# A change to a kernel

A Trainium2 kernel in Tile for eight cores. Each change is traced through the code before it is run; then its result is given, and at the end why.

## The inputs

The reference program's inputs, by name, type and shape, before any split over the cores:

~~~text
x: bfloat16 [2, 256, 56, 56]
L0_conv_w_g: bfloat16 [8, 16, 256]
L0_conv_b_g: bfloat16 [8, 16]
L0_conv_w_theta: bfloat16 [8, 16, 256]
L0_conv_b_theta: bfloat16 [8, 16]
L0_conv_w_phi: bfloat16 [8, 16, 256]
L0_conv_b_phi: bfloat16 [8, 16]
L0_conv_w_out: bfloat16 [256, 128]
L0_conv_b_out: bfloat16 [256]
L0_conv_gamma: bfloat16 [256]
L0_conv_beta: bfloat16 [256]
L0_conv_running_mean: bfloat16 [256]
L0_conv_running_var: bfloat16 [256]
L1_attn_W_attn: bfloat16 [256, 768]
L1_attn_W_proj: bfloat16 [256, 256]
L1_ffn_gate_w: bfloat16 [256, 8]
L1_ffn_gate_b: bfloat16 [8]
L1_ffn_W1: bfloat16 [8, 256, 512]
L1_ffn_b1: bfloat16 [8, 512]
L1_ffn_W2: bfloat16 [8, 512, 256]
L1_ffn_b2: bfloat16 [8, 256]
~~~

## The kernel

This version passes the check below.

~~~python
from contextlib import ExitStack
import concourse.bass as bass
from concourse import mybir, masks
BF = mybir.dt.bfloat16
F32 = mybir.dt.float32
I32 = mybir.dt.int32
ACT = mybir.ActivationFunctionType
ALU = mybir.AluOpType
AX = mybir.AxisListType
R8 = [list(range(8))]
N = 3136
NC = 1568
NR = 196
NT = 392
QB = 392
NE = 8
def input_shard_spec():
    return {}
def kernel(tc, ins, outs):
    nc = tc.nc
    out = outs[0]
    with ExitStack() as es:
        cst = es.enter_context(tc.sbuf_pool(name="cst", bufs=1))
        wk = es.enter_context(tc.sbuf_pool(name="wk", bufs=2))
        pS = es.enter_context(tc.psum_pool(name="pS", bufs=3))
        pA = es.enter_context(tc.psum_pool(name="pA", bufs=1))
        def misc(shape, dt=F32):
            return pS.tile(shape, dt, name="m", tag="S")
        def wide():
            return pS.tile([128, 2, 512], F32, name="S", tag="S")
        ident = cst.tile([128, 128], BF, name="ident")
        masks.make_identity(nc, ident[:])
        warm = cst.tile([128, 512], BF, name="warm")
        nc.vector.memset(warm[:], 0.0)
        ones = cst.tile([128, 128], BF, name="ones")
        nc.vector.memset(ones[:], 1.0 / 256)
        one = cst.tile([98, 128], BF, name="one")
        nc.vector.memset(one[:], 1.0)
        e5 = cst.tile([128, 1], F32, name="e5")
        nc.vector.memset(e5[:], 1e-5)
        rows = cst.tile([44, 128], BF, name="rows")
        nc.vector.memset(rows[:], 0.0)
        pid_sp = nc.sync.partition_id()
        pid_act = nc.scalar.partition_id()
        nat = {}
        for nm in ("phi", "g", "theta"):
            nat[nm] = cst.tile([128, 257], BF, name="n_" + nm)
        nc.sync.dma_start(out=nat["phi"][:, 0:256], in_=ins["L0_conv_w_phi"].rearrange("g d c -> (g d) c"))
        nc.scalar.dma_start(out=nat["g"][:, 0:256], in_=ins["L0_conv_w_g"].rearrange("g d c -> (g d) c"))
        brow = cst.tile([98, 256], BF, name="brow")
        for j, nm in enumerate(("phi", "g")):
            (nc.sync, nc.scalar)[j].dma_start(out=brow[:, 128 * j:128 * j + 128],
                              in_=ins["L0_conv_b_" + nm].rearrange("g d -> (g d)").unsqueeze(0).to_broadcast([98, 128]))
        x_sb = cst.tile([128, 2, 2, NT], BF, name="x_sb")
        xv = ins["x"].rearrange("b (k p) h w -> p k b (h w)", p=128)
        for c in range(2):
            for k in range(2):
                eng, pid = ((nc.sync, pid_sp), (nc.scalar, pid_act))[k]
                eng.dma_start(out=x_sb[:, c, k].rearrange("p (b t) -> p b t", b=2),
                              in_=xv[:, k, :, bass.ds(pid * NR + NC * c, NR)])
        nc.scalar.preload_act_table_set("natural_log_exp_and_others")
        nc.sync.dma_start(out=nat["theta"][:, 0:256], in_=ins["L0_conv_w_theta"].rearrange("g d c -> (g d) c"))
        wout = cst.tile([128, 2, 128], BF, name="wout")
        nc.sync.dma_start(out=wout[:], in_=ins["L0_conv_w_out"].rearrange("(k p) d -> p k d", p=128))
        vecs = ["L0_conv_b_out", "L0_conv_gamma", "L0_conv_beta", "L0_conv_running_mean", "L0_conv_running_var"]
        for i, nm in enumerate(vecs):
            nc.gpsimd.dma_start(out=rows[2 * i:2 * i + 2, :], in_=ins[nm].rearrange("(k p) -> k p", p=128))
        nc.gpsimd.dma_start(out=rows[10:11, :], in_=ins["L0_conv_b_theta"].rearrange("g d -> (g d)").unsqueeze(0))
        nc.gpsimd.dma_start(out=rows[12:44, :], in_=ins["L1_ffn_b1"].rearrange("e (c p) -> (e c) p", p=128))
        wat = cst.tile([128, 2, 768], BF, name="wat")
        nc.sync.dma_start(out=wat[:], in_=ins["L1_attn_W_attn"].rearrange("(k p) n -> p k n", p=128))
        wpr = cst.tile([64, 4, 256], BF, name="wpr")
        nc.sync.dma_start(out=wpr[:], in_=ins["L1_attn_W_proj"].rearrange("(h d) n -> d h n", d=64))
        gw = cst.tile([128, 2, 8], BF, name="gw")
        gb = cst.tile([98, 8], BF, name="gb")
        b2 = cst.tile([8, 256], BF, name="b2")
        nc.sync.dma_start(out=b2[:], in_=ins["L1_ffn_b2"][:, :])
        W1 = cst.tile([128, NE, 2, 512], BF, name="W1")
        W2 = cst.tile([128, NE, 4, 256], BF, name="W2")
        bd = cst.tile([128, 128], BF, name="bd")
        nc.gpsimd.memset(bd[:], 1.0)
        bdv = bd[:].rearrange("p (g d) -> p g d", d=16)
        nc.gpsimd.affine_select(out=bdv, in_=bdv, pattern=[[-16, 8], [0, 16]], base=0, channel_multiplier=1,
                                compare_op=ALU.is_ge, fill=0.0)
        nc.gpsimd.affine_select(out=bdv, in_=bdv, pattern=[[16, 8], [0, 16]], base=15, channel_multiplier=-1,
                                compare_op=ALU.is_ge, fill=0.0)
        Va = cst.tile([128, 25, 128], BF, name="Va")
        nc.gpsimd.memset(Va[:, :, 64:128], 1.0)
        tie = cst.tile([98, 8], F32, name="tie")
        for e in range(NE):
            nc.vector.memset(tie[:, e:e + 1], -1e-6 * e)
        wt = misc([128, 512])
        for i in range(8):
            nc.tensor.matmul(wt[:], lhsT=warm[:, 0:128], rhs=warm[:], start=True, stop=True)
        WT = cst.tile([128, 2, 256], BF, name="WT")
        for k in range(2):
            for j, nm in enumerate(("phi", "g")):
                pt = misc([128, 128], BF)
                nc.tensor.transpose(pt[:], nat[nm][:, 128 * k:128 * k + 128], ident[:])
                nc.vector.tensor_copy(WT[:, k, 128 * j:128 * j + 128], pt[:])
        Mc = cst.tile([128, 2, 16], F32, name="Mc")
        pg = cst.tile([98, 2, 2, 2, 256], BF, name="pg")
        for c in range(2):
            for b in range(2):
                pp = wide()
                for t in range(2):
                    o = NR * b + 98 * t
                    for k in range(2):
                        nc.tensor.matmul(pp[0:98, t, 0:256], lhsT=x_sb[:, c, k, o:o + 98], rhs=WT[:, k],
                                         start=(k == 0), stop=(k == 1))
                nc.vector.tensor_add(pg[:, b, c], pp[0:98, :, 0:256], brow[:].unsqueeze(1).to_broadcast([98, 2, 256]))
        for b in range(2):
            pm = misc([128, 128])
            for t in range(4):
                nc.tensor.matmul(pm[:], lhsT=pg[:, b, t // 2, t % 2, 0:128], rhs=pg[:, b, t // 2, t % 2, 128:256],
                                 start=(t == 0), stop=(t == 3))
            mm = wk.tile([128, 128], F32, name="mm")
            nc.vector.tensor_mul(mm[:], pm[:], bd[:])
            nc.vector.reduce_sum(Mc[:, b], mm[:].rearrange("p (g d) -> p d g", d=16), axis=AX.X)
        Mall = cst.tile([128, 8, 32], F32, name="Mall")
        with tc.collective(replica_groups=R8, shared_outs=[Mall[:]], sems=1) as cc:
            inc = cc.remote_dma_broadcast_einops(Mall[:], Mc[:].rearrange("p b d -> p (b d)"), remote_sem=cc.sems[0],
                                                 repeat="R p f -> S p R f")
            cc.wait_inc(cc.sems[0], inc, acquire=[Mall[:]])
        pt = misc([128, 44], BF)
        nc.tensor.transpose(pt[:], rows[:], ident[0:44, 0:44])
        cols = cst.tile([128, 44], F32, name="cols")
        nc.vector.tensor_copy(cols[:], pt[:])
        bout, gam, bet, rm, rv = (cols[:, 2 * i:2 * i + 2] for i in range(5))
        b1T = cols[:, 12:44]
        nc.vector.tensor_copy(nat["theta"][:, 256:257], cols[:, 10:11])
        inv = cst.tile([128, 2], F32, name="inv")
        nc.scalar.activation(inv[:], rv, ACT.Ln, bias=e5[:])
        nc.scalar.activation(inv[:], inv[:], ACT.Exp, scale=-0.5)
        nc.vector.tensor_mul(inv[:], inv[:], gam)
        cb = cst.tile([128, 2], F32, name="cb")
        nc.vector.tensor_sub(cb[:], bout, rm)
        nc.vector.tensor_mul(cb[:], cb[:], inv[:])
        nc.vector.tensor_add(cb[:], cb[:], bet)
        woT = cst.tile([128, 256], BF, name="woT")
        for k in range(2):
            nc.vector.tensor_scalar_mul(wout[:, k], wout[:, k], inv[:, k:k + 1])
            pt = misc([128, 128], BF)
            nc.tensor.transpose(pt[:], wout[:, k], ident[:])
            nc.vector.tensor_copy(woT[:, 128 * k:128 * k + 128], pt[:])
        wac = cst.tile([128, 2, 768], BF, name="wac")
        cen = cst.tile([128, 2, 128], BF, name="cen")
        nc.vector.tensor_sub(cen[:, 0], ident[:], ones[:])
        nc.vector.tensor_scalar_mul(cen[:, 1], ones[:], -1.0)
        for o in range(2):
            pw = wide()
            for s, w in ((0, 512), (1, 256)):
                for k in range(2):
                    nc.tensor.matmul(pw[:, s, 0:w], lhsT=cen[:, (o + k) % 2], rhs=wat[:, k, 512 * s:512 * s + w],
                                     start=(k == 0), stop=(k == 1))
            nc.scalar.copy(wac[:, o, 0:512].rearrange("p (h s d) -> p s h d", s=2, d=64),
                           pw[:, 0].rearrange("p (s h d) -> p s h d", s=2, d=64))
            nc.scalar.copy(wac[:, o, 512:768], pw[:, 1, 0:256])
        Ms = cst.tile([128, 32], F32, name="Ms")
        nc.vector.reduce_sum(Ms[:], Mall[:].rearrange("p r f -> p f r"), axis=AX.X)
        AT, bz, T1 = [], [], []
        for b in range(2):
            Mbd = wk.tile([128, 8, 16], BF, name="Mbd")
            nc.vector.scalar_tensor_tensor(out=Mbd[:], in0=bdv, scalar=1.0 / N,
                                           in1=Ms[:, 16 * b:16 * b + 16].unsqueeze(1).to_broadcast([128, 8, 16]),
                                           op0=ALU.mult, op1=ALU.mult)
            p1 = misc([128, 257])
            nc.tensor.matmul(p1[:], lhsT=Mbd[:].rearrange("p g d -> p (g d)"), rhs=nat["theta"][:], start=True, stop=True)
            T1.append(wk.tile([128, 257], BF, name="T1"))
            (nc.scalar.copy, nc.vector.tensor_copy)[b](T1[b][:], p1[:])
        for b in range(2):
            p2 = wide()
            at = wk.tile([128, 2, 256], BF, name="AT")
            for k in range(2):
                nc.tensor.matmul(p2[:, k, 0:256], lhsT=T1[b][:, 128 * k:128 * k + 128], rhs=woT[:], start=True, stop=True)
                (nc.scalar.copy, nc.vector.tensor_copy)[k](at[:, k], p2[:, k, 0:256])
            pb = misc([128, 2])
            for k in range(2):
                nc.tensor.matmul(pb[:, k:k + 1], lhsT=woT[:, 128 * k:128 * k + 128], rhs=T1[b][:, 256:257],
                                 start=True, stop=True)
            bb = wk.tile([128, 2], F32, name="bz")
            nc.vector.tensor_add(bb[:], pb[:], cb[:])
            AT.append(at)
            bz.append(bb)
        z = cst.tile([128, 2, 2, NT], BF, name="z")
        qk = cst.tile([128, 2, 8, NR], BF, name="qk")
        vT = cst.tile([64, 2, 8, NR], BF, name="vT")
        kq = cst.tile([128, N], BF, name="kq")
        qkf = qk[:].rearrange("p c r t -> p (c r t)")
        vTf = vT[:].rearrange("p c r t -> p (c r t)")
        def moments(src):
            sq = wk.tile([128, 2, NT], BF, name="sq")
            nc.vector.tensor_mul(sq[:], src, src)
            return sq
        def head(c):
            for o in range(2):
                pz = misc([128, NT])
                for b in range(2):
                    for k in range(2):
                        nc.tensor.matmul(pz[:, NR * b:NR * b + NR], lhsT=AT[b][:, k, 128 * o:128 * o + 128],
                                         rhs=x_sb[:, c, k, NR * b:NR * b + NR], start=(k == 0), stop=False)
                    nc.tensor.matmul(pz[:, NR * b:NR * b + NR], lhsT=ident[:], rhs=x_sb[:, c, o, NR * b:NR * b + NR],
                                     start=False, stop=True)
                for b in range(2):
                    bs = slice(NR * b, NR * b + NR)
                    nc.scalar.activation(z[:, c, o, bs], pz[:, bs], ACT.Relu, bias=bz[b][:, o:o + 1])
            yield
            sq = moments(z[:, c])
            pm = wide()
            for k in range(2):
                nc.tensor.matmul(pm[:, 0, 0:NT], lhsT=ones[:], rhs=z[:, c, k], start=(k == 0), stop=(k == 1))
            for k in range(2):
                nc.tensor.matmul(pm[:, 1, 0:NT], lhsT=ones[:], rhs=sq[:, k], start=(k == 0), stop=(k == 1))
            yield
            m2 = wk.tile([128, NT], F32, name="m2", bufs=1)
            nc.scalar.activation(m2[:], pm[:, 0, 0:NT], ACT.Square)
            va = wk.tile([128, NT], F32, name="va", bufs=1)
            nc.vector.tensor_sub(va[:], pm[:, 1, 0:NT], m2[:])
            nc.vector.tensor_scalar_max(va[:], va[:], 0.0)
            nc.scalar.activation(va[:], va[:], ACT.Ln, bias=e5[:])
            rs = wk.tile([128, NT], (BF, F32)[c], name="rs%d" % c, bufs=1)
            nc.scalar.activation(rs[:], va[:], ACT.Exp, scale=-0.5)
            yield
            qk_o = wk.tile([128, 8, NR], BF, name="qk_o")
            v_o = wk.tile([64, 8, NR], BF, name="v_o")
            qk_ov = qk_o[:].rearrange("p (b h) t -> p h b t", b=2)
            v_ov = v_o[:].rearrange("p (b h) t -> p h b t", b=2)
            rsv = rs[:].rearrange("p (b t) -> p b t", b=2)
            if c == 0:
                raw = wk.tile([128, 4, NT], BF, name="raw", bufs=1)
                raw2 = wk.tile([64, 4, NT], BF, name="raw2", bufs=1)
            for h in range(4):
                pq = [misc([128, NT]), pA.tile([128, NT], F32, name="a", tag="a%d" % (h % 2))][(h % 2) if c == 0 else 0]
                for k in range(2):
                    nc.tensor.matmul(pq[:], lhsT=wac[:, k, 128 * h:128 * h + 128], rhs=z[:, c, k], start=(k == 0), stop=(k == 1))
                if c == 0:
                    nc.scalar.copy(raw[:, h], pq[:])
                else:
                    nc.vector.tensor_mul(qk_ov[:, h], pq[:].rearrange("p (b t) -> p b t", b=2), rsv)
                    yield
            for h2 in range(2):
                pv = misc([128, NT])
                for k in range(2):
                    nc.tensor.matmul(pv[:], lhsT=wac[:, k, 512 + 128 * h2:640 + 128 * h2], rhs=z[:, c, k],
                                     start=(k == 0), stop=(k == 1))
                for u in range(2):
                    ps = slice(64 * u, 64 * u + 64)
                    if c == 0:
                        nc.vector.tensor_copy(raw2[:, 2 * h2 + u], pv[ps])
                    else:
                        nc.vector.tensor_mul(v_ov[:, 2 * h2 + u], pv[ps].rearrange("p (b t) -> p b t", b=2), rsv[ps])
                if c == 1:
                    yield
            if c == 0:
                for h in range(4):
                    nc.vector.tensor_mul(qk_ov[:, h], raw[:, h].rearrange("p (b t) -> p b t", b=2), rsv)
                for h in range(4):
                    (nc.gpsimd, nc.vector)[h % 2].tensor_mul(v_ov[:, h], raw2[:, h].rearrange("p (b t) -> p b t", b=2), rsv[0:64])
            with tc.collective(replica_groups=R8, shared_outs=[qk[:, c], vT[:, c]], sems=2) as cc:
                inc1 = cc.remote_dma_broadcast_einops(qk[:, c], qk_o[:], remote_sem=cc.sems[0],
                                                      rearrange="R p S f -> S p R f")
                inc2 = cc.remote_dma_broadcast_einops(vT[:, c], v_o[:], remote_sem=cc.sems[1],
                                                      rearrange="R p S f -> S p R f")
                cc.wait_inc(cc.sems[0], inc1, acquire=[qk[:, c]])
                cc.wait_inc(cc.sems[1], inc2, acquire=[vT[:, c]])
        def prep_kq(c):
            for i in range(4):
                sl = slice(NC * c + QB * i, NC * c + QB * i + QB)
                nc.vector.tensor_copy(kq[0:64, sl], qkf[64:128, sl])
                nc.vector.tensor_copy(kq[64:128, sl], qkf[0:64, sl])
        def prep_v(c):
            js = range(0, 13) if c == 0 else range(12, 25)
            end = NC * (c + 1)
            for j0 in range(js[0], js[-1] + 1, 8):
                nj = min(8, js[-1] + 1 - j0)
                pv = misc([128, 8, 64], BF)
                for j in range(j0, j0 + nj):
                    w = min(128, end - 128 * j)
                    nc.tensor.transpose(pv[0:w, j - j0, :], vTf[:, 128 * j:128 * j + w], ident[0:64, 0:64])
                full = nj if 128 * (j0 + nj) <= end else nj - 1
                nc.vector.tensor_copy(Va[:, j0:j0 + full, 0:64], pv[:, 0:full])
                if full < nj:
                    nc.vector.tensor_copy(Va[0:w, j, 0:64], pv[0:w, full])
                yield
        den = {}
        pend = []
        LAG = 3
        def flush(n):
            while len(pend) > n:
                pend.pop(0)()
        worst = cst.tile([128, 4], F32, name="worst")
        def row_max(i):
            mrow = wk.tile([1, QB], BF, name="mrow")
            for t in range(4):
                mx = wk.tile([98, 8], F32, name="mx")
                for kb in range(i + 1):
                    ps = misc([98, QB])
                    nc.tensor.matmul(ps[:], lhsT=qkf[0:64, QB * i + 98 * t:QB * i + 98 * t + 98],
                                     rhs=kq[0:64, QB * kb:QB * kb + QB], start=True, stop=True)
                    if kb < i:
                        nc.vector.reduce_max(mx[:, kb:kb + 1], ps[:], axis=AX.X)
                    else:
                        sd = wk.tile([98, QB], F32, name="d")
                        nc.vector.tensor_copy(sd[:], ps[:])
                        nc.gpsimd.affine_select(out=sd[:], in_=sd[:], pattern=[[-1, QB]], base=98 * t,
                                                channel_multiplier=1, compare_op=ALU.is_ge, fill=-3e38)
                        nc.vector.reduce_max(mx[:, kb:kb + 1], sd[:], axis=AX.X)
                m1 = wk.tile([98, 1], F32, name="m1")
                nc.vector.reduce_max(m1[:], mx[:, 0:i + 1], axis=AX.X)
                m2 = wk.tile([98, 1], BF, name="mneg")
                nc.vector.tensor_scalar_mul(m2[:], m1[:], -1.0)
                pt = misc([1, 98], BF)
                nc.tensor.transpose(pt[:], m2[:], ident[0:98, 0:98])
                nc.vector.tensor_copy(mrow[:, 98 * t:98 * t + 98], pt[:])
            return mrow
        def attend(i, y_o, hook=None, when=(), mrow=None):
            q0 = QB * i
            nk = (q0 + QB + 127) // 128
            diag = list(range(max(q0 // 128, 2), nk))
            order = [j for j in (0, 1) if j < nk] + diag + [j for j in range(2, nk) if j not in diag]
            st = dict(acc=None, cA=0, cB=0)
            def group(grp):
                S = wide()
                P = wk.tile([128, 2, QB], BF, name="P", bufs=5)
                lo = [max(0, 128 * j - q0) for j in grp]
                ws = [128 if j < nk - 1 else 32 * (1 + i // 4) for j in grp]
                for u, j in enumerate(grp):
                    side = u if mrow is None else 0
                    a, b = (qkf, kq) if side else (kq, qkf)
                    hs = slice(64 * side, 64 * side + 64)
                    nc.tensor.matmul(S[0:ws[u], u, lo[u]:QB], lhsT=a[hs, 128 * j:128 * j + ws[u]],
                                     rhs=b[hs, q0 + lo[u]:q0 + QB], start=True, stop=(mrow is None))
                    if mrow is not None:
                        nc.tensor.matmul(S[0:ws[u], u, lo[u]:QB], lhsT=one[0:1, 0:ws[u]], rhs=mrow[0:1, lo[u]:QB],
                                         start=False, stop=True)
                if max(lo) == 0 and min(ws) == 128:
                    nc.scalar.activation(P[:, 0:len(grp)], S[:, 0:len(grp), 0:QB], ACT.Exp, scale=0.125)
                else:
                    for u, j in enumerate(grp):
                        nc.scalar.activation(P[0:ws[u], u, lo[u]:], S[0:ws[u], u, lo[u]:QB], ACT.Exp, scale=0.125)
                for u, j in enumerate(grp):
                    w, c0, d1 = ws[u], lo[u], min(QB, 128 * j + 127 - q0)
                    if d1 > c0:
                        nc.gpsimd.affine_select(out=P[0:w, u, c0:d1], in_=P[0:w, u, c0:d1], pattern=[[1, d1 - c0]],
                                                base=q0 + c0 - 128 * j, channel_multiplier=-1,
                                                compare_op=ALU.is_ge, fill=0.0)
                def products():
                    if st["acc"] is None:
                        st["acc"] = [pA.tile([128, QB], F32, name="a", tag="a%d" % u) for u in range(2)]
                    acc = st["acc"]
                    for u, j in enumerate(grp):
                        w, c0 = ws[u], lo[u]
                        nc.tensor.matmul(acc[0][:, c0:], lhsT=Va[0:min(w, 64), j, :], rhs=P[0:min(w, 64), u, c0:],
                                         start=(st["cA"] == 0), stop=(st["cA"] == nk - 1), skip_group_check=True)
                        st["cA"] += 1
                        if w == 128:
                            nc.tensor.matmul(acc[1][:, c0:], lhsT=Va[64:128, j, :], rhs=P[64:128, u, c0:],
                                             start=(st["cB"] == 0), stop=(st["cB"] == nk - 2), skip_group_check=True)
                            st["cB"] += 1
                return products
            def finish():
                acc = st["acc"]
                u = i % 2
                tmp = wk.tile([128, QB], F32, name="tmp")
                nc.vector.tensor_copy(tmp[:], acc[0][:])
                if u == 0:
                    den["den"] = wk.tile([128, QB], F32, name="den")
                    den["num"] = []
                nc.vector.tensor_add(tmp[:], tmp[:], acc[1][:])
                nc.gpsimd.tensor_copy(den["den"][64 * u:64 * u + 64], tmp[64:128])
                den["num"].append(tmp)
                if u == 1:
                    den["rc"] = rc = wk.tile([128, QB], F32, name="rc")
                    den["last"] = normalise(dict(den))
            def normalise(den):
                rc = den["rc"]
                for v in range(4):
                    cs = slice(98 * v, 98 * v + 98)
                    nc.vector.reciprocal(rc[:, cs], den["den"][:, cs])
                    yield
                nc.vector.tensor_tensor_reduce(out=den["den"][:], in0=den["den"][:], in1=rc[:], scale=1.0, scalar=0.0, op0=ALU.add,
                                               op1=ALU.max, accum_out=worst[:, i // 2:i // 2 + 1])
                for v in range(2):
                    r = 2 * ((i - 1 + v) % 4)
                    eng = nc.vector if i == 7 or v == 1 else nc.gpsimd
                    eng.tensor_mul(y_o[:, r:r + 2, :], den["num"][v][0:64].rearrange("p (s t) -> p s t", s=2),
                                   rc[64 * v:64 * v + 64].rearrange("p (s t) -> p s t", s=2))
            for g0 in range(0, nk, 2):
                pv = group(order[g0:g0 + 2])
                last = g0 + 2 >= nk
                def run(pv=pv, last=last):
                    pv()
                    if last:
                        finish()
                pend.append(run)
                flush(LAG)
                for _ in range(when.count(g0 // 2) if when else 0):
                    next(hook, None)
        y = cst.tile([64, 2, 8, NR], BF, name="y")
        def send_y(c, y_o):
            with tc.collective(replica_groups=R8, shared_outs=[y[:, c]], sems=1) as cc:
                inc = cc.remote_dma_broadcast_einops(y[:, c], y_o[:], remote_sem=cc.sems[0],
                                                     rearrange="R p S f -> S p R f")
                cc.wait_inc(cc.sems[0], inc, acquire=[y[:, c]])
        t2 = cst.tile([128, 2, 2, NT], BF, name="t2")
        xn = cst.tile([128, 2, 2, NT], BF, name="xn")
        cwT = cst.tile([8, 2, NT], BF, name="cwT")
        cwd = [nc.dram_tensor("cwd%d" % c, [8, NT], BF) for c in range(2)]
        cwb = cst.tile([128, 2, 8, NT], BF, name="cwb")
        gwc = cst.tile([128, 2, 17], BF, name="gwc")
        def gate_weights():
            nc.vector.tensor_copy(gwc[:, :, 16], ones[:, 0:2])
            nc.vector.tensor_add(tie[:], tie[:], gb[:])
            for o in range(2):
                pg_ = misc([128, 8])
                for k in range(2):
                    nc.tensor.matmul(pg_[:], lhsT=cen[:, (o + k) % 2], rhs=gw[:, k], start=(k == 0), stop=(k == 1))
                nc.vector.tensor_copy(gwc[:, o, 0:8], pg_[:])
                nc.vector.tensor_sub(gwc[:, o, 8:16], pg_[:], gwc[:, o, 0:8])
        def rsqrt(v, shape):
            yv = wk.tile(shape, F32, name="nw")
            t = wk.tile(shape, F32, name="nt")
            nc.vector.tensor_single_scalar(yv[:].bitcast(I32), v[:].bitcast(I32), 1, op=ALU.arith_shift_right)
            nc.vector.tensor_scalar(out=yv[:].bitcast(I32), in0=yv[:].bitcast(I32), scalar1=-1.0, scalar2=float(0x5f3759df),
                                    op0=ALU.mult, op1=ALU.add)
            for _ in range(3):
                nc.vector.tensor_mul(t[:], yv[:], yv[:])
                nc.vector.scalar_tensor_tensor(out=t[:], in0=t[:], scalar=-0.5, in1=v[:], op0=ALU.mult, op1=ALU.mult)
                nc.vector.scalar_tensor_tensor(out=yv[:], in0=t[:], scalar=1.5, in1=yv[:], op0=ALU.add, op1=ALU.mult)
            return yv
        def post(c):
            pz = wide()
            for o in range(2):
                for h in range(4):
                    nc.tensor.matmul(pz[:, o, 0:NT].rearrange("p (b t) -> p b t", b=2), lhsT=wpr[:, h, 128 * o:128 * o + 128],
                                     rhs=y[:, c, h:h + 5:4, :], start=(h == 0), stop=(h == 3))
                nc.vector.tensor_add(t2[:, c, o], pz[:, o, 0:NT], z[:, c, o])
            sq = moments(t2[:, c])
            yield
            pl = misc([98, 4, 18])
            for t in range(4):
                ts = slice(98 * t, 98 * t + 98)
                for k in range(2):
                    nc.tensor.matmul(pl[:, t, 0:17], lhsT=t2[:, c, k, ts], rhs=gwc[:, k], start=(k == 0), stop=(k == 1))
                for k in range(2):
                    nc.tensor.matmul(pl[:, t, 17:18], lhsT=sq[:, k, ts], rhs=ones[:, 0:1], start=(k == 0), stop=(k == 1))
            st = wk.tile([98, 4, 18], F32, name="st")
            nc.vector.tensor_copy(st[:], pl[:])
            va = wk.tile([98, 4], F32, name="var")
            nc.vector.tensor_mul(va[:], st[:, :, 16], st[:, :, 16])
            nc.vector.tensor_sub(va[:], st[:, :, 17], va[:])
            nc.vector.tensor_scalar(out=va[:], in0=va[:], scalar1=0.0, scalar2=1e-5, op0=ALU.max, op1=ALU.add)
            rs = rsqrt(va, [98, 4])
            dg = wk.tile([98, 4, 98], BF, name="dg")
            for t in range(4):
                nc.vector.tensor_scalar_mul(dg[:, t], ident[0:98, 0:98], rs[:, t:t + 1])
            lg = wk.tile([98, 4, 8], F32, name="lg")
            nc.vector.tensor_add(lg[:], st[:, :, 0:8], st[:, :, 8:16])
            nc.vector.tensor_mul(lg[:], lg[:], rs[:].unsqueeze(2).to_broadcast([98, 4, 8]))
            nc.vector.tensor_add(lg[:], lg[:], tie[:].unsqueeze(1).to_broadcast([98, 4, 8]))
            m8 = wk.tile([98, 4, 8], F32, name="m8")
            for t in range(4):
                nc.vector.max(m8[:, t], lg[:, t])
            mask = wk.tile([98, 4, 8], F32, name="mask")
            nc.vector.tensor_tensor(out=mask[:], in0=lg[:], in1=m8[:, :, 1:2].to_broadcast([98, 4, 8]), op=ALU.is_ge)
            nc.vector.tensor_sub(lg[:], lg[:], m8[:, :, 0:1].to_broadcast([98, 4, 8]))
            yield
            ex = wk.tile([98, 4, 8], F32, name="ex")
            if c == 0:
                nc.scalar.activation(ex[:], lg[:], ACT.Exp)
            else:
                th = wk.tile([98, 4, 8], F32, name="th")
                nc.scalar.activation(th[:], lg[:], ACT.Tanh, scale=0.5)
                nc.vector.tensor_scalar(out=ex[:], in0=th[:], scalar1=-1.0, scalar2=1.0, op0=ALU.mult, op1=ALU.add)
                nc.vector.reciprocal(ex[:], ex[:])
                nc.vector.scalar_tensor_tensor(out=ex[:], in0=th[:], scalar=1.0, in1=ex[:], op0=ALU.add, op1=ALU.mult)
            sm = wk.tile([98, 4], F32, name="sm")
            nc.vector.reduce_sum(sm[:], ex[:], axis=AX.X)
            nc.vector.reciprocal(sm[:], sm[:])
            nc.vector.tensor_mul(ex[:], ex[:], mask[:])
            cw = wk.tile([98, 4, 8], BF, name="cw")
            nc.vector.tensor_mul(cw[:], ex[:], sm[:].unsqueeze(2).to_broadcast([98, 4, 8]))
            yield
            pt = misc([8, 4, 98], BF)
            for t in range(4):
                nc.tensor.transpose(pt[:, t], cw[:, t], ident[0:98, 0:98])
            nc.vector.tensor_copy(cwT[:, c], pt[:].rearrange("p t n -> p (t n)"))
            nc.sync.dma_start(out=cwd[c][:, :], in_=cwT[:, c])
            nc.sync.dma_start(out=cwb[:, c].rearrange("p e t -> p (e t)"),
                              in_=cwd[c][:, :].rearrange("e t -> (e t)").unsqueeze(0).to_broadcast([128, 8 * NT]))
            px = wide()
            for k in range(2):
                nc.tensor.matmul(px[:, 0, 0:NT], lhsT=ones[:], rhs=t2[:, c, k], start=(k == 0), stop=(k == 1))
            for t in range(4):
                nc.tensor.matmul(px[:, 1, 98 * t:98 * t + 98], lhsT=one[:], rhs=dg[:, t], start=True, stop=True)
            for k in range(2):
                d = wk.tile([128, NT], F32, name="d")
                nc.vector.tensor_sub(d[:], t2[:, c, k], px[:, 0, 0:NT])
                nc.vector.tensor_mul(xn[:, c, k], d[:], px[:, 1, 0:NT])
        allr = [cst.tile([128, 2, 2, 8, NR], BF, name="allr%d" % c) for c in range(2)]
        ov = out.rearrange("b (k p) h w -> p b k (h w)", p=128)
        def experts(c, o0, n, tag, hook=None, when=()):
            sl = slice(o0, o0 + n)
            if tag == "a":
                acc = [pA.tile([128, NT], F32, name="a", tag="a%d" % o) for o in range(2)]
            else:
                aw = wide()
                acc = [aw[:, o, 0:NT] for o in range(2)]
            for o in range(2):
                nc.tensor.matmul(acc[o][:, 0:n], lhsT=b2[:, 128 * o:128 * o + 128], rhs=cwT[:, c, sl], start=True, stop=False)
            def second(e, c2, hh):
                last = e == NE - 1 and c2 == 1
                for u, o in (((0, 0), (1, 0), (0, 1), (1, 1)) if last else ((0, 0), (0, 1), (1, 0), (1, 1))):
                    nc.tensor.matmul(acc[o][:, 0:n], lhsT=W2[:, e, 2 * c2 + u, 128 * o:128 * o + 128], rhs=hh[:, u, 0:n],
                                     start=False, stop=(last and u == 1))
            prev = []
            for e in range(NE):
                for c2 in range(2):
                    pf = wide()
                    for u in range(2):
                        q = 2 * c2 + u
                        for k in range(2):
                            nc.tensor.matmul(pf[:, u, 0:n], lhsT=W1[:, e, k, 128 * q:128 * q + 128], rhs=xn[:, c, k, sl],
                                             start=(k == 0), stop=(k == 1))
                    hh = wk.tile([128, 2, NT], BF, name="hh", bufs=4)
                    for u in range(2):
                        q = 4 * e + 2 * c2 + u
                        nc.scalar.activation(hh[:, u, 0:n], pf[:, u, 0:n], ACT.Gelu, bias=b1T[:, q:q + 1])
                    nc.vector.tensor_mul(hh[:, :, 0:n], hh[:, :, 0:n], cwb[:, c, e, sl].unsqueeze(1).to_broadcast([128, 2, n]))
                    prev.append((e, c2, hh))
                    if len(prev) > 2:
                        second(*prev.pop(0))
                    if 2 * e + c2 in when:
                        next(hook, None)
            for p in prev:
                second(*p)
            bs = range(o0 // NR, (o0 + n) // NR)
            snd = wk.tile([128, 2, NT], BF, name="snd")
            for o in range(2):
                nc.vector.tensor_add(snd[:, o, 0:n], acc[o][:, 0:n], t2[:, c, o, sl])
            with tc.collective(replica_groups=R8, shared_outs=[allr[c][:, b] for b in bs], sems=2 * len(bs)) as cc:
                incs = []
                for i, b in enumerate(bs):
                    for k in range(2):
                        incs.append(cc.remote_dma_broadcast_einops(
                            allr[c][:, b, k], snd[:, k, NR * i:NR * i + NR], remote_sem=cc.sems[2 * i + k],
                            repeat="R p f -> S p R f"))
                for i, b in enumerate(bs):
                    for k in range(2):
                        cc.wait_inc(cc.sems[2 * i + k], incs[2 * i + k], acquire=[allr[c][:, b, k]])
            for b in bs:
                for k in range(2):
                    nc.sync.dma_start(out=ov[:, b, k, NC * c:NC * c + NC], in_=allr[c][:, b, k].rearrange("p r t -> p (r t)"))
        for _ in head(0):
            pass
        def keep_warm(src, n):
            pd = pA.tile([128, NT], F32, name="a", tag="a1")
            for _ in range(n):
                nc.tensor.matmul(pd[:], lhsT=ones[:], rhs=src, start=True, stop=True)
        h1 = head(1)
        next(h1)
        prep_kq(0)
        next(h1)
        keep_warm(z[:, 0, 0], 8)
        keep_warm(z[:, 1, 1], 6)
        y_o = [wk.tile([64, 8, NR], BF, name="y_o") for c in range(2)]
        def early():
            yield from prep_v(0)
            yield from h1
        e1 = early()
        attend(0, y_o[0], e1, (0, 0, 1))
        attend(1, y_o[0], e1, (0, 1, 2, 3))
        attend(2, y_o[0], e1, (0, 1, 3, 4))
        def late():
            for _ in e1:
                pass
            yield
            yield from den["last"]
            yield
            prep_kq(1)
            yield
        attend(3, y_o[0], late(), (0, 1, 2, 3, 4, 5, 5))
        def exchange():
            for _ in prep_v(1):
                pass
            yield
            yield from den["last"]
            yield
            send_y(0, y_o[0])
            nc.vector.tensor_copy(gw[0:1, 0, 0:1], y[0:1, 0, 0, 0:1])
            nc.vector.tensor_copy(gb[0:1, 0:1], y[0:1, 0, 0, 0:1])
            nc.sync.dma_start(out=gw[:], in_=ins["L1_ffn_gate_w"].rearrange("(k p) n -> p k n", p=128))
            nc.sync.dma_start(out=gb[:], in_=ins["L1_ffn_gate_b"][:].unsqueeze(0).to_broadcast([98, 8]))
            nc.vector.tensor_copy(W1[0:1, :, 0, 0], y[0:1, 0, :, 0])
            nc.vector.tensor_copy(W2[0:1, :, 0, 0], y[0:1, 0, :, 0])
            for e in range(NE):
                nc.sync.dma_start(out=W1[:, e], in_=ins["L1_ffn_W1"][e].rearrange("(k p) n -> p k n", p=128))
                nc.sync.dma_start(out=W2[:, e], in_=ins["L1_ffn_W2"][e].rearrange("(k p) n -> p k n", p=128))
            yield
        attend(4, y_o[1], exchange(), (0, 3, 4, 5, 6, 7, 7))
        p0 = post(0)
        attend(5, y_o[1], p0, (9,))
        def middle():
            gate_weights()
            yield
            yield from p0
        p1 = middle()
        attend(6, y_o[1], p1, (1, 2, 7, 10))
        for _ in p1:
            pass
        attend(7, y_o[1], den["last"], (1, 2, 3, 4, 5))
        flush(0)
        def hidden():
            yield from den["last"]
            send_y(1, y_o[1])
            with tc.collective(replica_groups=R8, shared_outs=[wall[:]], sems=1) as cc:
                inc = cc.remote_dma_broadcast_einops(wall[:], worst[:], remote_sem=cc.sems[0], repeat="R p f -> S p R f")
                cc.wait_inc(cc.sems[0], inc, acquire=[wall[:]])
            yield
            yield from post(1)
        wall = cst.tile([128, 8, 4], F32, name="wall")
        experts(0, 0, NT, "a", hidden(), (0, 1, 2, 3, 4, 6, 7, 11, 13))
        experts(1, 0, NR, "m")
        experts(1, NR, NR, "a")
        wm = wk.tile([128, 1], F32, name="wm")
        nc.vector.reduce_max(wm[:], wall[:].rearrange("p r f -> p (r f)"), axis=AX.X)
        wf = wk.tile([1, 1], F32, name="wf")
        nc.vector.tensor_max(wf[:], wm[0:1], wm[64:65])
        flag = cst.tile([1, 1], I32, name="flag")
        nc.vector.tensor_single_scalar(flag[:], wf[:], 1e25, op=ALU.is_gt)
        redo = nc.values_load(flag[0:1, 0:1], min_val=0, max_val=1)
        with tc.If(redo > 0):
            for c in range(2):
                yr = wk.tile([64, 8, NR], BF, name="y_o")
                for i in range(4 * c, 4 * c + 4):
                    attend(i, yr, mrow=row_max(i))
                    if i % 2:
                        flush(0)
                        for _ in den["last"]:
                            pass
                send_y(c, yr)
            for c in range(2):
                for _ in post(c):
                    pass
                experts(c, 0, NT, "a")
~~~

## The check

Each version is built for the chip and then run in the instruction-level simulator with its race detector on. The run must end, and the outputs must be finite and agree with the reference within bounds. A version can fail by a data race, a semaphore race, a deadlock, NaN or inf, wrong values, a read of memory that it has not written, or a refusal by the build. The simulator fills memory that was never written with NaN and refuses most reads of bytes that still belong to an earlier tile. Tile gives a tile its slot at its first write; tiles of one tag take their slots in the order in which the code first writes them, while other ready work may be reordered; a deadlock over slots is found when the kernel is built. The race detector takes semaphore waits and drains, with what follows from them, as order. Queue order serves between TensorE's matmuls and transposes, except in the row-tile case below; on another engine it does not order a compute instruction's write after an earlier compute instruction's read, whatever the distance. It also counts as data races, when nothing orders them, two engines on one PSUM bank and 32-partition quadrant, reads included; two matmuls from different row tiles of one tiling mode into one bank and quadrant; and two Pool instructions in which different Q7 cores both read or both write the same 16 partitions, the cores being counted from each operand's start partition. A wait on an engine's compute instruction covers its earlier compute instructions. Most reads of SBUF or PSUM bytes last written under another tensor's name are refused, padding included.

## Change 1, to the kernel above

~~~diff
--- before.py
+++ after.py
@@ -217,6 +217,7 @@
             va = wk.tile([128, NT], F32, name="va", bufs=1)
             nc.vector.tensor_sub(va[:], pm[:, 1, 0:NT], m2[:])
             nc.vector.tensor_scalar_max(va[:], va[:], 0.0)
+            yield
             nc.scalar.activation(va[:], va[:], ACT.Ln, bias=e5[:])
             rs = wk.tile([128, NT], (BF, F32)[c], name="rs%d" % c, bufs=1)
             nc.scalar.activation(rs[:], va[:], ACT.Exp, scale=-0.5)
@@ -227,8 +228,8 @@
             v_ov = v_o[:].rearrange("p (b h) t -> p h b t", b=2)
             rsv = rs[:].rearrange("p (b t) -> p b t", b=2)
             if c == 0:
-                raw = wk.tile([128, 4, NT], BF, name="raw", bufs=1)
-                raw2 = wk.tile([64, 4, NT], BF, name="raw2", bufs=1)
+                raw = wk.tile([128, 4, NT], BF, name="raw", tag="y_o")
+                raw2 = wk.tile([64, 4, NT], BF, name="raw2", tag="y_o")
             for h in range(4):
                 pq = [misc([128, NT]), pA.tile([128, NT], F32, name="a", tag="a%d" % (h % 2))][(h % 2) if c == 0 else 0]
                 for k in range(2):
@@ -361,7 +362,7 @@
             def finish():
                 acc = st["acc"]
                 u = i % 2
-                tmp = wk.tile([128, QB], F32, name="tmp")
+                tmp = wk.tile([128, QB], F32, name="tmp", bufs=4)
                 nc.vector.tensor_copy(tmp[:], acc[0][:])
                 if u == 0:
                     den["den"] = wk.tile([128, QB], F32, name="den")
@@ -557,58 +558,55 @@
             pd = pA.tile([128, NT], F32, name="a", tag="a1")
             for _ in range(n):
                 nc.tensor.matmul(pd[:], lhsT=ones[:], rhs=src, start=True, stop=True)
+        order = es.enter_context(ExitStack())
+        order.enter_context(tc.manual_schedule(engines={mybir.EngineType.PE, mybir.EngineType.Activation,
+                                                        mybir.EngineType.DVE, mybir.EngineType.Pool}))
+        def chain(*parts):
+            for p in parts:
+                if callable(p):
+                    p()
+                else:
+                    for _ in p:
+                        yield
+            yield
         h1 = head(1)
         next(h1)
+        keep_warm(z[:, 0, 0], 6)
         prep_kq(0)
         next(h1)
-        keep_warm(z[:, 0, 0], 8)
         keep_warm(z[:, 1, 1], 6)
-        y_o = [wk.tile([64, 8, NR], BF, name="y_o") for c in range(2)]
-        def early():
-            yield from prep_v(0)
-            yield from h1
-        e1 = early()
-        attend(0, y_o[0], e1, (0, 0, 1))
-        attend(1, y_o[0], e1, (0, 1, 2, 3))
-        attend(2, y_o[0], e1, (0, 1, 3, 4))
-        def late():
-            for _ in e1:
-                pass
-            yield
+        next(h1)
+        y_o = [wk.tile([64, 8, NR], BF, name="y_o", tag="y_o") for c in range(2)]
+        for _ in prep_v(0):
+            pass
+        attend(0, y_o[0], h1, (1,))
+        attend(1, y_o[0], h1, (0, 1, 2, 3))
+        attend(2, y_o[0], h1, (0, 1, 3))
+        def run(gen):
+            def go():
+                for _ in gen() if callable(gen) else gen:
+                    pass
+            return go
+        def last():
             yield from den["last"]
-            yield
-            prep_kq(1)
-            yield
-        attend(3, y_o[0], late(), (0, 1, 2, 3, 4, 5, 5))
-        def exchange():
-            for _ in prep_v(1):
-                pass
-            yield
-            yield from den["last"]
-            yield
+        attend(3, y_o[0], chain(last(), lambda: prep_kq(1), (None,), run(lambda: prep_v(1))),
+               (0, 1, 2, 3, 4, 5, 6))
+        def weights():
             send_y(0, y_o[0])
-            nc.vector.tensor_copy(gw[0:1, 0, 0:1], y[0:1, 0, 0, 0:1])
-            nc.vector.tensor_copy(gb[0:1, 0:1], y[0:1, 0, 0, 0:1])
+            nc.gpsimd.tensor_copy(gw[0:1, 0, 0:1], y[0:1, 0, 0, 0:1])
+            nc.gpsimd.tensor_copy(gb[0:1, 0:1], y[0:1, 0, 0, 0:1])
+            nc.gpsimd.tensor_copy(W1[0:1, :, 0, 0], y[0:1, 0, :, 0])
+            nc.gpsimd.tensor_copy(W2[0:1, :, 0, 0], y[0:1, 0, :, 0])
             nc.sync.dma_start(out=gw[:], in_=ins["L1_ffn_gate_w"].rearrange("(k p) n -> p k n", p=128))
             nc.sync.dma_start(out=gb[:], in_=ins["L1_ffn_gate_b"][:].unsqueeze(0).to_broadcast([98, 8]))
-            nc.vector.tensor_copy(W1[0:1, :, 0, 0], y[0:1, 0, :, 0])
-            nc.vector.tensor_copy(W2[0:1, :, 0, 0], y[0:1, 0, :, 0])
             for e in range(NE):
                 nc.sync.dma_start(out=W1[:, e], in_=ins["L1_ffn_W1"][e].rearrange("(k p) n -> p k n", p=128))
                 nc.sync.dma_start(out=W2[:, e], in_=ins["L1_ffn_W2"][e].rearrange("(k p) n -> p k n", p=128))
-            yield
-        attend(4, y_o[1], exchange(), (0, 3, 4, 5, 6, 7, 7))
+        attend(4, y_o[1], last(), (3, 4, 5, 6, 7))
         p0 = post(0)
-        attend(5, y_o[1], p0, (9,))
-        def middle():
-            gate_weights()
-            yield
-            yield from p0
-        p1 = middle()
-        attend(6, y_o[1], p1, (1, 2, 7, 10))
-        for _ in p1:
-            pass
-        attend(7, y_o[1], den["last"], (1, 2, 3, 4, 5))
+        attend(5, y_o[1], chain(weights, (None,), p0), (3, 9))
+        attend(6, y_o[1], chain(gate_weights, (None,), p0), (2, 3, 10))
+        attend(7, y_o[1], chain(p0, last()), (1, 3, 4, 5, 6, 7))
         flush(0)
         def hidden():
             yield from den["last"]
@@ -619,9 +617,10 @@
             yield
             yield from post(1)
         wall = cst.tile([128, 8, 4], F32, name="wall")
-        experts(0, 0, NT, "a", hidden(), (0, 1, 2, 3, 4, 6, 7, 11, 13))
+        experts(0, 0, NT, "a", hidden(), (0, 1, 1, 2, 2, 5, 7, 10, 11))
         experts(1, 0, NR, "m")
         experts(1, NR, NR, "a")
+        order.close()
         wm = wk.tile([128, 1], F32, name="wm")
         nc.vector.reduce_max(wm[:], wall[:].rearrange("p r f -> p (r f)"), axis=AX.X)
         wf = wk.tile([1, 1], F32, name="wf")
@@ -631,7 +630,7 @@
         redo = nc.values_load(flag[0:1, 0:1], min_val=0, max_val=1)
         with tc.If(redo > 0):
             for c in range(2):
-                yr = wk.tile([64, 8, NR], BF, name="y_o")
+                yr = wk.tile([64, 8, NR], BF, name="y_o", tag="y_o")
                 for i in range(4 * c, 4 * c + 4):
                     attend(i, yr, mrow=row_max(i))
                     if i % 2:
~~~

### Trace

1. Hunks in order.
 (a) `head`: a new `yield` after `tensor_scalar_max(va...)`. It affects the number of steps of `h1` and the lifetime of `pm` (PSUM tag S) and `va`.
 (b) `raw`, `raw2` move from private one-slot tags to tag `y_o` in `wk` (2 slots).
 (c) `tmp` gets `bufs=4`.
 (d) `manual_schedule` over PE, Activation, DVE and Pool; new `chain`, `run`, `last` and `weights`. The hook lists of `attend` 0 to 7 change, and the marker copies into `gw`, `gb`, `W1`, `W2` move from vector to gpsimd.
 (e) The hook list of `experts(0, ...)` becomes `(0, 1, 1, 2, 2, 5, 7, 10, 11)`, followed by `order.close()`.
 (f) `yr` gets the explicit tag `y_o`.

2. Does (a) still let `head(1)` finish? Its yields for c = 1 are: after `z`, after `pm`, the new one, after `rs`, four in the h loop, two in the h2 loop. That is ten yields, so eleven calls reach the end. Three bare `next(h1)` precede the attends. `attend(0)` gives 1 at index 1 (nk = 519//128 = 4, two groups). `attend(1)` gives 4 (nk = 7, four groups). `attend(2)` gives 3 at 0, 1, 3 (nk = 10, five groups). The sum is 11, so the collectives for `qk[:, 1]` and `vT[:, 1]` are issued at index 3 of `attend(2)`.

3. Does `pm` hold an S slot too long under a fixed order? It is written in call 2 and last read by `tensor_sub(va[:], pm[:, 1, 0:NT], m2[:])` in call 3. Only `keep_warm` (tag a1) lies between. No later S tile precedes that reader.

4. Tag `y_o`: `raw` is 4·392·2 = 3136 bytes per partition, `y_o` is 8·196·2 = 3136. `head(0)` finishes all reads of `raw` and `raw2` before `y_o[0]` is first written, in the normalise run during `attend(3)`. `y_o[1]` takes the other slot in `attend(7)`. `yr` follows `send_y(0)`, which reads `y_o[0]`. Two slots suffice. Space: −6272 for the old tags, +2·1568 for `tmp`, so the total falls.

5. `tmp` under program order. LAG is 3, so `finish(i)` runs at index 2 of `attend(i+1)`. Pair (0,1) gets its tmps in `attend(1)` and `attend(2)` and is last read when normalise ends at index 4 of `attend(3)`. `finish(2)` writes a third `tmp` at index 2 of `attend(3)`, before that reader. Two slots would lock; `bufs=4` closes it. `den` and `rc` have two slots for at most two live pairs. `P` has 5 slots against 3 pending plus one new.

6. The chain of `attend(3)` (nk = 13, seven groups): four reciprocal steps at 0 to 3; at 4 the products into `y_o[0]`, then `prep_kq(1)`, then the `(None,)` yield; at 5 `prep_v(1)`. All of it follows the collectives of step 2 in program order, and `attend(4)` comes later. `Va[:, 12]` is rewritten while `attend(3)` still uses its first 32 rows; the same values are written and Tile tracks the access.

7. `attend(4)` (nk = 16, eight groups): `last()` is called at 3 to 7, after `finish(3)` at index 2 set `den["last"]`. Five calls end it. `y_o[0]` is complete before `send_y(0)` at index 3 of `attend(5)`.

8. Marker copies on gpsimd: operands are SBUF only, [1,1] or [1,8] on both sides, so the engine may do them. The DMAs into `gw`, `gb`, `W1`, `W2` overwrite those bytes and are made to wait by Tile. `gate_weights` reads `gw` in `attend(6)`, after the loads in program order.

9. `p0` passes through three chains. `post` has three yields, so four calls end it. `attend(5)` at 9: call 1. `attend(6)` at 3 and 10: calls 2 and 3 (index 2 is `gate_weights`). `attend(7)` at 1: call 4, and the same step falls through to `last()`. The chains use `for _ in p: yield`, so dropping a chain does not close `p0`. `den["last"]` at that moment is pair (4,5), set at index 2 of `attend(6)`. Its remaining steps come at 3, 4, 5, 6. Complete.

10. Now `hidden()` in `experts(0)`. Its steps: normalise yields four times (calls 1 to 4). Call 5 ends normalise, does `send_y(1, ...)` and the `wall` collective, and yields. `post(1)` then needs calls 6, 7, 8 for its three yields and call 9 for its tail. Nine calls are required. Are nine given? The tuple has nine entries, but `experts` tests `if 2 * e + c2 in when: next(hook, None)`. That is membership, unlike `attend`, which loops over `when.count(...)`. Each value of 2·e + c2 from 0 to 15 occurs once, so a repeated 1 or 2 counts once. Calls happen at 0, 1, 2, 5, 7, 10, 11: seven. The old tuple had nine distinct entries.

11. By hand: 0, 1, 2, 5 run the four reciprocals. 7 runs the products, `send_y(1)` and `wall`. 10 runs step 1 of `post(1)`: `t2[:, 1]` and `sq`. 11 runs step 2, down to `mask` and the subtraction from `lg`. Nothing calls the generator again; `hidden()` was passed inline and is dropped.

12. What is missing? The fourth part of `post(1)` holds `nc.vector.tensor_copy(cwT[:, c], ...)`, the DMAs into `cwd[1]` and `cwb[:, 1]`, and `nc.vector.tensor_mul(xn[:, c, k], ...)`. For c = 1 none is emitted before `experts(1, 0, NR, "m")`. The only other writer is `post(c)` inside `tc.If(redo > 0)`, later in the code. `experts(1, ...)` begins with `nc.tensor.matmul(acc[o][:, 0:n], lhsT=b2[...], rhs=cwT[:, c, sl], ...)`, then reads `xn[:, 1]` and `cwb[:, 1]`. The three tiles have slots through their c = 0 halves, so the read is addressable, but the c = 1 bytes were never written.

13. Could something stop it earlier? PE slots in `experts`: "m" holds one S slot as `aw` and rotates `pf` over two. Tags a0 and a1 are free after `flush(0)`. `hh` needs 3 of 4 slots. No slot cycle shows. How `manual_schedule` itself is built is not printed.

14. Weighing: the unwritten reads of `cwT[:, 1]`, `xn[:, 1]` and `cwb[:, 1]` are certain on every schedule, since the instructions do not exist. Those bytes hold NaN fill, so a NaN would be the second face of the same fault. The forecast is a read of never-written memory, met first at the `b2`·`cwT` matmul of `experts(1, 0, NR, "m")`.

Verdict before the run: it reads memory that it has not written, or goes out of bounds (chance of passing: 3 in 100).

### Result

The version read memory that it had not written, or went out of bounds.

~~~text
concourse.bass_interp.WorkerFailure: Worker process crashed during simulation: 1 (exit code 1), 4 (exit code 1), 6 (exit code 1), 7 (exit code 1), 8 (exit code 1)
Worker 1 raised RuntimeError: Attempt to read data for sbuf tensor cwT_328 (id: 57) accessed memory that's uninitialized
(The other workers' errors are in this exception's `raised`, and on stderr.)
~~~

## Trying a fix

Steps 10 to 12 found this fault: `cwT_328` is `cwT`, whose c = 1 half the undispatched tail of `post(1)` should fill. The repair must supply nine calls from the nine printed entries; counting them, as `attend` does, keeps the change's intended places.

~~~diff
--- before.py
+++ after.py
@@ -532,5 +532,5 @@
                     if len(prev) > 2:
                         second(*prev.pop(0))
-                    if 2 * e + c2 in when:
+                    for _ in range(when.count(2 * e + c2)):
                         next(hook, None)
             for p in prev:
~~~

Two calls each at 1 and 2 end normalisation and issue `send_y(1)` and `wall` at 2. Steps of `post(1)` follow at 5, 7 and 10, with its tail at 11, so `cwT[:, 1]`, `cwb[:, 1]` and `xn[:, 1]` are written before `experts(1)`. Each S tile is read before its slot is needed again. The main risk is a race or wrong value that the early stop hid, perhaps from the fixed order or the Pool markers. Chance of passing: 77 in 100.

The patched version passed the check.

The run confirms that `cwT[:, 1]` is now written before it is read, and that nothing further fails behind the early stop; the risks named in the forecast did not appear. The patched version was not run on a chip. The patch cures the fault: it emits the two missing parts of `post(1)`, the third (down to `cw`) and the tail, adds no order beyond the tuple's, and gives up no part of the change. `attend` already counts, so no other place needs mending.

## Why change 1 failed

The deciding rule is that a tile must be written, in the half that is read, before the read. It comes from the check. The missing writes come from the code, where `experts` tests membership while `attend` counts repeats.

Before the change the same `if` was safe because the tuple's nine entries were distinct. On a chip the second expert half would use whatever bytes lay in those halves (not run).

The trace in hindsight. Steps 10 to 12 decided the case, and their counts hold; the patched version bears them out by passing.

Step 6 is false in "while `attend(3)` still uses its first 32 rows": j = 12 lies in the group at index 2, whose products are emitted by the flush at index 5, before the hook call at 5 that runs `prep_v(1)`. Its reads precede the rewrite in program order.

Step 1 is loose in two places. In (a) the new `yield` follows the last reader of `pm`, the `tensor_sub`, so it leaves the lifetime of `pm` alone and lengthens only that of `va`. In (d) `attend(1)` keeps its tuple `(0, 1, 2, 3)` and changes only its generator.

Step 13 noted that the inside of `manual_schedule` is not printed; both versions got past the build, so no deadlock over slots was found.

To carry over. When a change edits the tuple that paces a generator hook, check whether the consumer tests membership or counts repeats, then count the generator's yields plus its tail against the calls really made before the first read of what the tail writes.
